# Re-timing of the attention loop: LayerNorm tails moved from GpSimd to VectorE, PSUM evacuation shifted to later slots, new hold estimates in the bank planner

A Trainium2 kernel in raw Bass, reviewed for correctness before it was run.

## The reference

~~~python
import numpy as np
import jax
import jax.numpy as jnp
def _softmax(x, axis=-1):
    return jax.nn.softmax(x, axis=axis)
def _gelu(x):
    return jax.nn.gelu(x, approximate=True)
def _silu(x):
    return jax.nn.silu(x)
def _sigmoid(x):
    return jax.nn.sigmoid(x)
def _layernorm(x, axis=-1, eps=1e-05):
    m = jnp.mean(x, axis=axis, keepdims=True)
    v = jnp.var(x, axis=axis, keepdims=True)
    return (x - m) / jnp.sqrt(v + eps)
def _scatter_add(tgt, idx, src, axis=0):
    return tgt.at[idx].add(src)
def _segment_sum(src, seg, n):
    return jax.ops.segment_sum(src, seg, n)
kernel_name = 'mk_sandwich_d1_jaxref_r4_6669b2'
def setup_inputs(seed: int=0):
    np.random.seed(seed)
    _w = jnp.asarray
    def _L0_attn_setup():
        import math
        import jax, jax.numpy as jnp
        import numpy as np
        B, S, D, H, DH = (2, 512, 256, 16, 64)
        INNER = H * DH
        def _l2norm(t):
            n = jnp.linalg.norm(t, axis=-1, keepdims=True)
            return t / jnp.maximum(n, 1e-12)
        key = jax.random.key(seed)
        k0, k1, k2, k3 = jax.random.split(key, 4)
        x = jax.random.normal(k0, (B, S, D), dtype=jnp.float32)
        w_q = jax.random.normal(k1, (D, INNER), dtype=jnp.float32) * 0.02
        w_kv = jax.random.normal(k2, (D, 2 * INNER), dtype=jnp.float32) * 0.02
        w_out = jax.random.normal(k3, (INNER, D), dtype=jnp.float32) * 0.02
        b_out = jnp.zeros((D,), dtype=jnp.float32)
        scale_init = -math.log(math.log2(S ** 2 - S))
        scale = jnp.full((1, H, 1, 1), scale_init, dtype=jnp.float32)
        return {'x': x, 'w_q': w_q, 'w_kv': w_kv, 'w_out': w_out, 'b_out': b_out, 'scale': scale}
    _L0_attn_in = _L0_attn_setup()
    def _L0_ffn_setup():
        import jax, jax.numpy as jnp
        import numpy as np
        D_IN, D_HID = (256, 1024)
        def _ternary(key, shape):
            return jax.random.randint(key, shape, -1, 2).astype(jnp.float32)
        def _tlin(x, w, s):
            return jnp.einsum('bsi,oi->bso', x, w) * s
        key = jax.random.key(seed)
        ks = jax.random.split(key, 12)
        inv = lambda fan: 1.0 / np.sqrt(fan).astype(np.float32)
        return {'x': jax.random.normal(ks[0], (4, 512, D_IN), dtype=jnp.float32), 'w1_w': _ternary(ks[1], (D_HID, D_IN)), 'w1_s': jax.random.uniform(ks[2], (D_HID,), dtype=jnp.float32) * inv(D_IN), 'w2_w': _ternary(ks[3], (D_HID, D_IN)), 'w2_s': jax.random.uniform(ks[4], (D_HID,), dtype=jnp.float32) * inv(D_IN), 'h1_w': _ternary(ks[5], (D_HID, D_HID)), 'h1_s': jax.random.uniform(ks[6], (D_HID,), dtype=jnp.float32) * inv(D_HID), 'h2_w': _ternary(ks[7], (D_HID, D_HID)), 'h2_s': jax.random.uniform(ks[8], (D_HID,), dtype=jnp.float32) * inv(D_HID), 'w3_w': _ternary(ks[9], (D_IN, D_HID)), 'w3_s': jax.random.uniform(ks[10], (D_IN,), dtype=jnp.float32) * inv(D_HID)}
    _L0_ffn_in = _L0_ffn_setup()
    _d = {'L0_attn_x': _L0_attn_in['x'], 'L0_attn_w_q': _L0_attn_in['w_q'], 'L0_attn_w_kv': _L0_attn_in['w_kv'], 'L0_attn_w_out': _L0_attn_in['w_out'], 'L0_attn_b_out': _L0_attn_in['b_out'], 'L0_attn_scale': _L0_attn_in['scale'], 'L0_ffn_w1_w': _L0_ffn_in['w1_w'], 'L0_ffn_w1_s': _L0_ffn_in['w1_s'], 'L0_ffn_w2_w': _L0_ffn_in['w2_w'], 'L0_ffn_w2_s': _L0_ffn_in['w2_s'], 'L0_ffn_h1_w': _L0_ffn_in['h1_w'], 'L0_ffn_h1_s': _L0_ffn_in['h1_s'], 'L0_ffn_h2_w': _L0_ffn_in['h2_w'], 'L0_ffn_h2_s': _L0_ffn_in['h2_s'], 'L0_ffn_w3_w': _L0_ffn_in['w3_w'], 'L0_ffn_w3_s': _L0_ffn_in['w3_s']}
    _x0 = _d['L0_attn_x']
    _d['L0_attn_x'] = jax.random.normal(jax.random.fold_in(jax.random.key(seed), 1), (8, 512, 256), dtype=_x0.dtype)
    del _x0
    return _d
def reference(L0_attn_x, L0_attn_w_q, L0_attn_w_kv, L0_attn_w_out, L0_attn_b_out, L0_attn_scale, L0_ffn_w1_w, L0_ffn_w1_s, L0_ffn_w2_w, L0_ffn_w2_s, L0_ffn_h1_w, L0_ffn_h1_s, L0_ffn_h2_w, L0_ffn_h2_s, L0_ffn_w3_w, L0_ffn_w3_s):
    def _L0_attn_ref(x, w_q, w_kv, w_out, b_out, scale):
        import math
        import jax, jax.numpy as jnp
        import numpy as np
        B, S, D, H, DH = (2, 512, 256, 16, 64)
        INNER = H * DH
        def _l2norm(t):
            n = jnp.linalg.norm(t, axis=-1, keepdims=True)
            return t / jnp.maximum(n, 1e-12)
        b, s, _ = x.shape
        h = scale.shape[1]
        q = (x @ w_q).reshape(b, s, h, -1).transpose(0, 2, 1, 3)
        kv = x @ w_kv
        k, v = jnp.split(kv, 2, axis=-1)
        k = k.reshape(b, s, h, -1).transpose(0, 2, 1, 3)
        v = v.reshape(b, s, h, -1).transpose(0, 2, 1, 3)
        q = _l2norm(q) * jnp.exp(scale)
        k = _l2norm(k)
        sim = jnp.einsum('bhid,bhjd->bhij', q, k)
        attn = jax.nn.softmax(sim, axis=-1)
        out = jnp.einsum('bhij,bhjd->bhid', attn, v)
        out = out.transpose(0, 2, 1, 3).reshape(b, s, h * out.shape[-1])
        return out @ w_out + b_out
    def _L0_ffn_ref(x, w1_w, w1_s, w2_w, w2_s, h1_w, h1_s, h2_w, h2_s, w3_w, w3_s):
        import jax, jax.numpy as jnp
        import numpy as np
        D_IN, D_HID = (256, 1024)
        def _ternary(key, shape):
            return jax.random.randint(key, shape, -1, 2).astype(jnp.float32)
        def _tlin(x, w, s):
            return jnp.einsum('bsi,oi->bso', x, w) * s
        h = jax.nn.silu(_tlin(x, w1_w, w1_s)) * _tlin(x, w2_w, w2_s)
        h = jax.nn.gelu(_tlin(h, h1_w, h1_s), approximate=False)
        h = jax.nn.gelu(_tlin(h, h2_w, h2_s), approximate=False)
        return _tlin(h, w3_w, w3_s)
    x = L0_attn_x
    x = x + _layernorm(_L0_attn_ref(_layernorm(x, axis=-1), L0_attn_w_q, L0_attn_w_kv, L0_attn_w_out, L0_attn_b_out, L0_attn_scale), axis=-1)
    x = x + _layernorm(_L0_ffn_ref(_layernorm(x, axis=-1), L0_ffn_w1_w, L0_ffn_w1_s, L0_ffn_w2_w, L0_ffn_w2_s, L0_ffn_h1_w, L0_ffn_h1_s, L0_ffn_h2_w, L0_ffn_h2_s, L0_ffn_w3_w, L0_ffn_w3_s), axis=-1)
    return x
_drawn_inputs = setup_inputs
def setup_inputs(seed=0):
    import zlib
    import numpy as np
    out = dict(_drawn_inputs(seed))
    spreads = {'L0_attn_b_out': (0.0, 0.1), 'L0_attn_scale': (-2.8902151584625244, 0.2)}
    factors = {}
    for name, (base, spread) in spreads.items():
        noise = np.random.default_rng([zlib.crc32(name.encode()), seed]).standard_normal(out[name].shape)
        drawn = base * np.exp(spread * noise) if base else spread * noise
        out[name] = jnp.asarray(drawn.astype(out[name].dtype))
    for name, factor in factors.items():
        out[name] = (out[name] * factor).astype(out[name].dtype)
    return out
~~~

## The kernel before

This version passed the check below.

Parts that the change does not touch are left out, as marked.

~~~python
import concourse.bass as bass
from concourse import mybir
from contextlib import ExitStack
import numpy as np
B, S, D, H, DH = 8, 512, 256, 16, 64
HP = H // 2
NT = S // 128
HID = 1024
KH = HID // 128
EPS = 1e-5
TINY = 1e-24
TOP = 80.0
NG = B * H
NP = B * HP
NQ = B * 4
NU = 2 * NG
SLOTS = NU + 13
HEAD = NU + 2
FLAG_AT = (NU - 2, NU + 7)
f32, f32r, i32 = mybir.dt.float32, mybir.dt.float32r, mybir.dt.int32
ALU, ACT, AX = mybir.AluOpType, mybir.ActivationFunctionType, mybir.AxisListType
class Queue:
    def __init__(self, engine, sems):
        self.e, self.sems, self.seen = engine, sems, {}
    def wait_ge(self, name, value):
        if value > self.seen.get(name, 0):
            self.e.wait_ge(self.sems[name], value)
            self.seen[name] = value
class Semaphores(dict):
    def __init__(self, nc, ctx):
        super().__init__()
        self.nc, self.ctx = nc, ctx
    def __missing__(self, name):
        self[name] = self.ctx.enter_context(self.nc.semaphore("s_" + name))
        return self[name]
WPOS = {0: 1, 1: 2, 2: 3, 3: 4, 7: 5, 4: 6, 5: 7, 6: 8}
WQ = {0: 2, 1: 4, 2: 7, 3: 8}
WO_ALL = 12
def slot(i):
    g, c = divmod(i, 2)
    return g, c, g // H, i % 8, i < NU
def tiles_of(i):
    todo = {6: [(i // 8 + 2, 0)], 0: [(i // 8 + 1, 1)], 1: [(i // 8 + 1, 2)], 2: [(i // 8 + 1, 3)]}.get(i % 8, [])
    return [NT * Q + t for Q, t in todo if Q < NQ]
def values_of(i):
    Q = i // 8 + 1
    return 2 * Q + i % 8 - 3 if i % 8 in (3, 4) and Q < NQ else None
def pair_of(i):
    n = 2 * (i // 8) + {0: 1, 5: 2}.get(i % 8, NP)
    return n if n < NP else None
def quad_of(i):
    n = (i - 15) // 8
    return n if i % 8 == 7 and 0 <= n < NQ else None
def bank_plan():
    order = [(u, -2) for u in [("x", 0), ("x", 1)] + [("qk", t) for t in range(NT)]]
    order += [(u, -1) for u in [("v", 0), ("Tk", 0), ("Tq", 0), ("v", 1), ("qk", NT)]]
    for i in range(SLOTS):
        b = slot(i)[2]
        order += [(("qk", u), i) for u in tiles_of(i)]
        if values_of(i) is not None:
            order.append((("v", values_of(i)), i))
        if pair_of(i) is not None:
            order += [(("Tk", pair_of(i)), i), (("Tq", pair_of(i)), i)]
        if quad_of(i) is not None:
            order += [(("y", 2 * quad_of(i)), i), (("y", 2 * quad_of(i) + 1), i)]
        if b + 1 < B and i % 32 in (19, 20):
            order.append((("x", 2 * (b + 1) + i % 32 - 19), i))
        if i == NU - 3:
            order += [(("x3", 0), i), (("x3", 1), i)]
        if i in FLAG_AT:
            order.append((("flag", FLAG_AT.index(i)), i))
    order += [(("flag", 2), SLOTS), (("flag", 3), SLOTS)]
    order += [(("x3", n), SLOTS + n) for n in range(2, 2 * B)]
    plan, last, free = {}, {}, {0: -3, 1: -3, 2: -3}
    for n, (user, i) in enumerate(order):
        bank = user[1] % 2 if user[0] == "x3" else 2 if i == SLOTS else min(free, key=free.get)
        plan[user] = bank, last.get(bank)
        last[bank], free[bank] = user, i + n / len(order) + {"qk": 1, "x": 1.5}.get(user[0], 0)
    return plan
PLAN = bank_plan()
def wait_bank(q, user):
    bank, before = PLAN[user]
    if before is not None:
        kind, n = before
        if kind == "x":
            q.wait_ge("xh", n + 1)
            q.wait_ge("xl", n + 1)
        elif kind == "qk":
            q.wait_ge("qkn", n + 1)
        elif kind == "v":
            q.wait_ge("vh", 2 * (n + 1))
            q.wait_ge("vl", 2 * (n + 1))
        elif kind == "Tq":
            q.wait_ge("thq", n + 1)
            q.wait_ge("tlq", n + 1)
        elif kind == "Tk":
            q.wait_ge("thk", n + 1)
            q.wait_ge("tlk", n + 1)
        elif kind == "y":
            q.wait_ge("yb", n + 1)
        elif kind == "flag":
            q.wait_ge("flag", n + 1)
        elif kind == "x3":
# ... lines 104 to 106 left out
def free0(q):
    q.wait_ge("v", 4 * 4 * B)
    q.wait_ge("qk", NQ * NT)
def free1(q):
    free0(q)
    q.wait_ge("Tq", NP)
    q.wait_ge("Tk", NP)
def free2(q):
    q.wait_ge("pv", NU)
    q.wait_ge("ph", NU)
    q.wait_ge("pl", NU)
    q.wait_ge("ssum", NQ * NT)
def free3(q):
    q.wait_ge("out", 2 * NQ)
    q.wait_ge("ona", NP)
    q.wait_ge("onb", NP)
    q.wait_ge("nl", NP)
def free4(q):
    q.wait_ge("x1r", NT * B)
FIRST = {0: 0, 1: 4, 2: 12, 3: 20}
COUNT = {0: 4, 1: 8, 2: 8, 3: 2}
PIECES = 22
def layer_of(n):
    return 0 if n < 4 else 1 if n < 12 else 2 if n < 20 else 3
def copy_at(i):
    n, r = divmod(i - 10, 8)
    return n if r == 0 and 0 <= n < PIECES else None
LOAD_AT = (NU - 10, NU - 8) + tuple(range(NU - 6, NU + 13))
COUNT_AT = (NU - 7, NU - 5, NU - 3, NU - 2) + tuple(range(NU, NU + 8))
def load_at(i):
    return LOAD_AT.index(i) if i in LOAD_AT else None
def count_at(i):
    return COUNT_AT.index(i) if i in COUNT_AT else None
MS = ((0, 1), (2,), (3,), (4,), (5,), (6,), (7,))
def grp(b, n, m):
    return 32 * b + (2 * m + 2 if n == 0 else 8 + 8 * n + m + 1)
def hcount(b, n, m):
    return 24 * b + 8 * n + m + 1
def wait_last(q, b, n):
    if n == 0:
        q.wait_ge("w3", NT * b)
    else:
        q.wait_ge("grp", grp(b, n - 1, KH - 1))
def sync_program(q, M):
    e, S = q.e, q.sems
    stage = M.stage
    def load_x(b):
        if b:
            q.wait_ge("xT", 2 * b)
        e.dma_start(M.xt[:, :, :], M.x[b]).then_inc(S["x"], 16)
    def load_wo(k):
        if k >= 2:
            q.wait_ge("wh", 9 + k - 2)
            q.wait_ge("wl", 9 + k - 2)
        e.dma_start(M.ostage[k % 2], M.wout[:, 2 * k:2 * k + 2, :]).then_inc(S[f"wldo{k}"], 16)
    def stack(n, odd):
        g, own = 2 * n + odd, slice(64 * odd, 64 * odd + 64)
        to = M.stack[:, g % 3, :, :].bitcast(f32)
        for name in ("thk", "thq", "tlk", "tlq"):
            q.wait_ge(name, n + 1)
# ... lines 167 to 186 left out
    def load_xr(b):
        q.wait_ge("x1", 16 * b)
        q.wait_ge("wh", WO_ALL)
        q.wait_ge("wl", WO_ALL)
        e.dma_start(M.xr[:, :, :], M.x[b]).then_inc(S["xr"], 16)
    def store_x1(b):
        q.wait_ge("x1r", NT * b + NT)
        e.dma_start(M.x1[b], M.xr[:, :, :]).then_inc(S["x1"], 16)
    def load_xv(b):
        if b >= 2:
            q.wait_ge(f"store{b % 2}", 16 * (b // 2))
        q.wait_ge("x1", 16 * (b + 1))
        free0(q)
        e.dma_start(M.xv[:, b % 2, :, :], M.x1[b]).then_inc(S[f"x1{b % 2}"], 16)
    load_x(0)
    for n in range(8):
        e.dma_start(stage[n], M.wqkv[:, n % 2, n // 2, :]).then_inc(S[f"wld{n}"], 16)
    for k in range(2):
        load_wo(k)
    for name, dst, src in M.constants:
        e.dma_start(dst, src).then_inc(S["cst"], 16)
    for odd in (0, 1):
        stack(0, odd)
    for i in range(SLOTS):
        g, c, b, r, live = slot(i)
        i32_, pb = i % 32, i // 32 - 1
        if i in (5, 6):
            load_wo(i - 3)
        if i % 2 == 0 and 0 <= i // 2 - 2 < NG:
            take_sums(i // 2 - 2)
        if i % 4 == 0 and 0 <= i // 4 - 2 < NP:
            spread_rec(i // 4 - 2)
        if pair_of(i) is not None:
            stack(pair_of(i), 0)
        if i and pair_of(i - 1) is not None:
            stack(pair_of(i - 1), 1)
        if i % 4 == 3 and 0 <= i // 4 - 1 < NP:
            store_rec(i // 4 - 1)
        if i - NU == 10:
            store_x1(B - 1)
        if 0 <= pb < B - 1 and i32_ == 15:
            store_x1(pb)
        if b + 1 < B and i32_ == 0:
            load_x(b + 1)
        if live and i32_ == 18:
            load_xr(b)
        if i == NU - 11:
            load_xv(0)
    free4(q)
    e.dma_start(M.s3b[:, :], M.s3).then_inc(S["s3"], 16)
    for b in range(1, B):
        load_xv(b)
def pool_program(q, M):
    e, S = q.e, q.sems
    e.memset(M.ident[:, :], 0.0).then_inc(S["c0"])
    e.memset(M.half[:, :], -0.5).then_inc(S["c0"])
    e.memset(M.ones[:, :], 1.0).then_inc(S["one"])
    for part, value in enumerate((1.0, 0.0)):
        e.memset(M.V[:, :, part, 64:65].bitcast(f32), value).then_inc(S["vc"])
    q.wait_ge("c0", 2)
    e.affine_select(out=M.ident[:, :], in_=M.ident[:, :], compare_op=ALU.not_equal, fill=1.0, base=0,
                    pattern=[[-1, 128]], channel_multiplier=1).then_inc(S["c1"])
    q.wait_ge("vc", 2)
    q.wait_ge("c1", 1)
    e.memset(M.stack[64:128, :, 2, :].bitcast(f32), 0.0).then_inc(S["tz"])
    q.wait_ge("tz", 1)
    def norm_root(b):
        q.wait_ge("ve", b + 1)
        e.tensor_tensor(M.rd[:, :], M.ve[:, :], M.half[:, 0:NT], ALU.pow).then_inc(S["rd"])
    def head_root(u):
        ss, rs, qd = M.ss[:, u % 2, :], M.rs[:, u % 2, :], (u // NT) % 4
        q.wait_ge("ssum", u + 1)
        e.tensor_scalar_max(ss, ss, TINY).then_inc(S["smax"])
        q.wait_ge("smax", u + 1)
        q.wait_ge("qkn", u - 1)
        e.tensor_tensor(rs, ss, M.half[:, :], ALU.pow).then_inc(S["rs"])
        q.wait_ge("rs", u + 1)
        q.wait_ge("eq", 3)
        e.tensor_tensor(rs, rs, M.eq[:, qd, :, :, :].rearrange("p b c d -> p (b c d)"), ALU.mult).then_inc(S["rq"])
    def normal_even(n):
        q.wait_ge("nl", n - 1)
        q.wait_ge(f"rb{n % 2}", 16 * (n // 2 + 1))
        q.wait_ge("ev", 2 * n + 1)
        e.tensor_tensor(M.on[0:64, n % 2, :], M.Ev[0:64, (2 * n) % 4, :], M.Rb[0:64, n % 2, :],
                        ALU.mult).then_inc(S["onb"])
    def o_high(n):
        q.wait_ge("ona", n + 1)
        q.wait_ge("onb", n + 1)
        q.wait_ge("out", 2 * (n // 2) - 2)
        e.tensor_copy(M.nh[:, n % 2, :], M.on[:, n % 2, :]).then_inc(S["nh"])
    def o_low(n):
        q.wait_ge("nh", n + 1)
        e.tensor_tensor(M.nl[:, n % 2, :], M.on[:, n % 2, :], M.nh[:, n % 2, :].bitcast(f32),
                        ALU.subtract).then_inc(S["nl"])
    def ln1b(b, t):
        q.wait_ge("rd", b + 1)
        e.tensor_scalar(M.xt[:, t, :], M.xt[:, t, :], M.mv[:, t, 0:1], M.rd[:, t:t + 1],
                        ALU.subtract, ALU.mult).then_inc(S["xn"])
    def finish2(b, t):
        q.wait_ge("rd2", b + 1)
        e.tensor_scalar(M.y[:, t, :], M.y[:, t, :], M.mv2[:, t, 0:1], M.rd2[:, t:t + 1],
                        ALU.subtract, ALU.mult).then_inc(S["yn"])
        q.wait_ge("yn", NT * b + t + 1)
        q.wait_ge("xr", 16 * (b + 1))
        e.tensor_tensor(M.xr[:, t, :], M.xr[:, t, :], M.y[:, t, :], ALU.add).then_inc(S["x1r"])
    def out_root(b):
        q.wait_ge("ve2", b + 1)
        e.tensor_tensor(M.rd2[:, :], M.ve2[:, :], M.half[:, 0:NT], ALU.pow).then_inc(S["rd2"])
    def norm_root3(b):
        q.wait_ge("ve3", b + 1)
        e.tensor_tensor(M.rd[:, :], M.ve[:, :], M.half[:, 0:NT], ALU.pow).then_inc(S["rd3"])
    def out_root4(b):
        q.wait_ge("ve4", b + 1)
        e.tensor_tensor(M.rd2[:, :], M.ve2[:, :], M.half[:, 0:NT], ALU.pow).then_inc(S["rd4"])
    def store(b):
        q.wait_ge("x2", NT * b + NT)
        e.dma_start(M.out[b], M.xv[:, b % 2, :, :]).then_inc(S[f"store{b % 2}"], 16)
    norm_root(0)
    for t in range(NT):
        ln1b(0, t)
    for t in range(NT + 1):
        head_root(t)
    for i in range(SLOTS):
        g, c, b, r, live = slot(i)
        i32_, pb = i % 32, i // 32 - 1
        if i % 4 == 2 and 0 <= i // 4 - 2 < NP:
            normal_even(i // 4 - 2)
            o_high(i // 4 - 2)
            o_low(i // 4 - 2)
        for u in tiles_of(i):
            head_root(u)
        if i - NU == 8:
            out_root(B - 1)
        if i - NU == 9:
            for t in range(NT):
                finish2(B - 1, t)
        if 0 <= pb < B - 1:
            if i32_ == 11:
                out_root(pb)
            if i32_ in (12, 13):
                finish2(pb, 2 * (i32_ - 12))
                finish2(pb, 2 * (i32_ - 12) + 1)
        if b + 1 < B:
            if i32_ == 7:
                norm_root(b + 1)
            if i32_ == 15:
                for t in range(NT):
                    ln1b(b + 1, t)
        if i == NU - 7:
            norm_root3(0)
    for b in range(B):
        for n in range(3):
            for m in range(KH):
                if n == 1:
                    if b and m == NT - 1:
                        out_root4(b - 1)
                    elif b and m == KH - 1:
                        store(b - 1)
                if n == 2 and b + 1 < B and m == 2:
                    norm_root3(b + 1)
    out_root4(B - 1)
    store(B - 1)
    q.wait_ge(f"store{B % 2}", 16 * (B // 2))
    q.wait_ge(f"store{(B - 1) % 2}", 16 * (B // 2))
def act_program(q, M):
    e, S = q.e, q.sems
    e.dma_start(M.bb[:, :], M.bout).then_inc(S["bb"], 16)
    e.dma_start(M.es[:, :], M.scale).then_inc(S["sc"], 16)
    q.wait_ge("sc", 16)
    e.activation(M.es[:, :], M.es[:, :], ACT.Exp).then_inc(S["es"])
    def x_high(b, k):
        bank = PLAN["x", 2 * b + k][0]
        q.wait_ge("xT", 2 * b + k + 1)
# ... lines 360 to 368 left out
    def square(u):
        bank = PLAN["qk", u][0]
        q.wait_ge("qk", u + 1)
        q.wait_ge("ssum", u)
        e.activation(M.sq[:, :], M.G[bank][:, :], ACT.Square).then_inc(S["sq"])
# ... lines 374 to 379 left out
    def turn_high(n, j):
        bank = PLAN["Tk" if j else "Tq", n][0]
        q.wait_ge("Tk" if j else "Tq", n + 1)
        wait_stacked(q, n - 1)
        e.activation(M.turned[:, 1 if j else 2, :], M.G[bank][:, :], ACT.Copy).then_inc(S["thk" if j else "thq"])
# ... lines 385 to 449 left out
    for i in range(SLOTS):
        g, c, b, r, live = slot(i)
        if copy_at(i) is not None:
            copy_piece(copy_at(i))
        if b + 1 < B and i % 32 == 21:
# ... lines 455 to 462 left out
        if i in (5, 6, 12, 13):
            split_wo(i - 5 if i < 7 else i - 10)
        for u in tiles_of(i):
            square(u)
        if values_of(i) is not None:
            v_high(values_of(i))
        if pair_of(i) is not None:
            turn_high(pair_of(i), 1)
            turn_high(pair_of(i), 0)
        if b + 1 < B and i % 32 == 21:
            x_high(b + 1, 1)
        if HEAD <= i < HEAD + 7:
            for m in MS[i - HEAD]:
                gate(0, 0, m)
                high0(0, m)
        if load_at(i) is not None:
            load_piece(load_at(i))
        if i == NU - 3:
            x3_high(0)
    for b in range(B):
# ... lines 483 to 501 left out
        for odd in range(2):
            for part in range(2):
                q.wait_ge(f"k{n % 2}{odd}{part}", 16 * (n // 2 + 1))
def vector_program(q, M):
    e, S = q.e, q.sems
    e.memset(M.eq[:, :, :, :, :].rearrange("p a b c d -> p (a b c d)"), 1.0).then_inc(S["eq"])
    q.wait_ge("es", 1)
    for j in range(2):
        q.wait_ge("eq", 1)
        e.tensor_copy(M.eq[:, :, j, 0, :], M.es[:, :].rearrange("p (a b d) -> p a b d", a=4, b=2)[:, :, j, :]
                      ).then_inc(S["eq"])
    e.tensor_scalar(M.sh[:, :], M.es[:, :], -1.0, TOP, ALU.mult, ALU.add).then_inc(S["sh"])
    q.wait_ge("sh", 1)
    e.tensor_scalar_min(M.sh[:, :], M.sh[:, :], 0.0).then_inc(S["sh"])
    def stats(src, t, st, mv, name, n):
        e.bn_stats(st[:, t, :], src).then_inc(S[name + "a"])
        q.wait_ge(name + "a", n)
        e.bn_aggr(mv[:, t, :], st[:, t, :]).then_inc(S[name + "b"])
    def ln1(b, t):
        q.wait_ge("x", 16 * (b + 1))
        q.wait_ge("xn", NT * b)
        stats(M.xt[:, t, :], t, M.st, M.mv, "ln1", NT * b + t + 1)
        if t == NT - 1:
            q.wait_ge("ln1b", NT * b + NT)
            e.tensor_scalar_add(M.ve[:, :], M.mv[:, :, 1], EPS).then_inc(S["ve"])
    def x_low(b, k):
        bank = PLAN["x", 2 * b + k][0]
        q.wait_ge("xh", 2 * b + k + 1)
        q.wait_ge("v", 16 * b)
        e.tensor_tensor(M.xl[:, k, :], M.G[bank][:, :], M.xh[:, k, :].bitcast(f32), ALU.subtract).then_inc(S["xl"])
    def split_w(n):
        qd, k = divmod(n, 2)
        q.wait_ge("wh", WPOS[n])
        e.tensor_tensor(M.wl[:, k, qd, :], M.stage[n], M.wh[:, k, qd, :].bitcast(f32),
                        ALU.subtract).then_inc(S["wl"])
    def split_wo(k):
        o = slice(2 * k, 2 * k + 2)
        q.wait_ge("wh", 9 + k)
        e.tensor_tensor(M.ol[:, o, :], M.ostage[k % 2], M.oh[:, o, :].bitcast(f32), ALU.subtract).then_inc(S["wl"])
    def head_sums(u):
        q.wait_ge("sq", u + 1)
        q.wait_ge("rs", u - 1)
        e.reduce_sum(M.ss[:, u % 2, :], M.sq[:, :].rearrange("p (h d) -> p h d", d=DH), AX.X).then_inc(S["ssum"])
    def head_scale(u):
        Q, t = divmod(u, NT)
        bank = PLAN["qk", u][0]
        r = M.rs[:, u % 2, :].unsqueeze(2).to_broadcast([128, 8, DH])
        q.wait_ge("rq", u + 1)
        q.wait_ge("Tq", 2 * Q - 2)
        q.wait_ge("Tk", 2 * Q - 2)
        e.tensor_tensor(M.qk[:, Q % 2, t, :].rearrange("p (h d) -> p h d", d=DH),
                        M.G[bank][:, :].rearrange("p (h d) -> p h d", d=DH), r, ALU.mult).then_inc(S["qkn"])
    def v_low(n):
        bank = PLAN["v", n][0]
        q.wait_ge("vh", 2 * n + 2)
        q.wait_ge("pv", 8 * (n // 2 - 1))
        for src, hi, lo in M.v_move(bank, n):
            e.tensor_tensor(lo, src, hi.bitcast(f32), ALU.subtract).then_inc(S["vl"])
    def turn_low(n, j):
        bank = PLAN["Tk" if j else "Tq", n][0]
        q.wait_ge("thk" if j else "thq", n + 1)
        wait_stacked(q, n - 1)
        high, low = (1, 0) if j else (2, 3)
        e.tensor_tensor(M.turned[:, low, :], M.G[bank][:, :], M.turned[:, high, :].bitcast(f32), ALU.subtract
                        ).then_inc(S["tlk" if j else "tlq"])
    def p_low(u):
        q.wait_ge("ph", u + 1)
        q.wait_ge("pv", u - 2)
        e.tensor_tensor(M.Pl[:, u % 3, :], M.P[:, u % 2, :], M.Ph[:, u % 3, :].bitcast(f32),
                        ALU.subtract).then_inc(S["pl"])
    def invert(n):
        for odd in range(2):
            q.wait_ge(f"dp{n % 2}{odd}", 16 * (n // 2 + 1))
        if n >= 2:
            q.wait_ge(f"rw{n % 2}", 16 * (n // 2))
        e.reciprocal(M.Rp[:, n % 2, :], M.Dp[:, n % 2, :]).then_inc(S["rp"])
    def normal_odd(n):
        q.wait_ge("nl", n - 1)
        q.wait_ge(f"rb{n % 2}", 16 * (n // 2 + 1))
        q.wait_ge("ev", 2 * n + 2)
        e.tensor_tensor(M.on[64:128, n % 2, :], M.Ev[64:128, (2 * n + 1) % 4, :], M.Rb[64:128, n % 2, :],
                        ALU.mult).then_inc(S["ona"])
    def add_part(Q, half):
        n = 2 * Q + half
        y = M.y[:, 2 * half:2 * half + 2, :]
        q.wait_ge("out", n + 1)
        if Q % 4 == 0:
            q.wait_ge("bb", 16)
            q.wait_ge("wl", WPOS[7])
            q.wait_ge("x1r", NT * (Q // 4))
        q.wait_ge("yb", n - 1)
        e.tensor_tensor(y, M.G[PLAN["y", n][0]][:, :].rearrange("p (a b) -> p a b", a=2),
                        y if Q % 4 else M.bb[:, :].unsqueeze(1).to_broadcast([128, 2, 256]), ALU.add).then_inc(S["yb"])
    def finish(b, t):
        q.wait_ge("yb", 8 * b + 7 + t // 2)
        stats(M.y[:, t, :], t, M.st2, M.mv2, "ln2", NT * b + t + 1)
        if t == NT - 1:
            q.wait_ge("ln2b", NT * b + NT)
            e.tensor_scalar_add(M.ve2[:, :], M.mv2[:, :, 1], EPS).then_inc(S["ve2"])
    def count_piece(n):
        layer = layer_of(n)
        q.wait_ge(f"f{n}", 16)
        q.wait_ge("cnt", n)
        words = M.flat_place[n].bitcast(mybir.dt.uint16)
        e.tensor_scalar(M.junk[:, :], words[:, 0:2048:2], 0.0, None, ALU.not_equal, ALU.add,
                        accum_out=M.cnt[:, n:n + 1]).then_inc(S["cnt"])
        if n + 1 == FIRST[layer] + COUNT[layer]:
            q.wait_ge("cnt", n + 1)
            e.reduce_sum(M.tot[:, layer:layer + 1], M.cnt[:, FIRST[layer]:n + 1], AX.X).then_inc(S["tot"])
    def flag(layer):
        q.wait_ge("fsum", layer + 1)
        bank = PLAN["flag", layer][0]
        e.tensor_copy(M.flag[:, layer:layer + 1], M.G[bank][:, 0:1]).then_inc(S["flag"])
    def norm3(b, t):
        q.wait_ge(f"x1{b % 2}", 16 * (b // 2 + 1))
        q.wait_ge("xn3", NT * b)
        stats(M.xv[:, b % 2, t, :], t, M.st, M.mv, "ln3", NT * b + t + 1)
        if t == NT - 1:
            q.wait_ge("ln3b", NT * b + NT)
            e.tensor_scalar_add(M.ve[:, :], M.mv[:, :, 1], EPS).then_inc(S["ve3"])
    def norm3b(b, t):
        q.wait_ge("rd3", b + 1)
        q.wait_ge("xT3", 2 * b)
        free1(q)
        e.tensor_scalar(M.xn[:, t, :], M.xv[:, b % 2, t, :], M.mv[:, t, 0:1], M.rd[:, t:t + 1],
                        ALU.subtract, ALU.mult).then_inc(S["xn3"])
    def x3_low(b):
        for k in range(2):
            bank = PLAN["x3", 2 * b + k][0]
            q.wait_ge("xh3", 2 * b + k + 1)
            e.tensor_tensor(M.xl3[:, k, :], M.TB[bank][:, :], M.xh3[:, k, :].bitcast(f32),
                            ALU.subtract).then_inc(S["xl3"])
    def gate(b, m):
        u = m % 2
# ... lines 636 to 638 left out
        e.scalar_tensor_tensor(out=M.hr[:, u, :], in0=M.FB[(2 * m + 1) % 4][:, :], scalar=M.sc["s2"][:, m:m + 1],
                               in1=M.gg[:, u, :], op0=ALU.mult, op1=ALU.mult).then_inc(S["ed"])
    def halves(b, n, m):
        dst = (b + n) % 2
# ... lines 643 to 649 left out
            e.tensor_copy(hi, raw).then_inc(S["hh"])
            q.wait_ge("hh", 16 * b + 8 * (n - 1) + m + 1)
        wait_last(q, b, n)
        (free3 if dst else free2)(q)
        e.tensor_tensor(lo, raw, hi.bitcast(f32), ALU.subtract).then_inc(S["hl"])
    def finish4(b, t):
        q.wait_ge("w3", NT * b + NT)
        q.wait_ge("s3", 16)
        q.wait_ge("x2", NT * b)
        free4(q)
        e.tensor_tensor(M.yf[:, t, :], M.WB[t // 2][:, (t % 2) * 256:(t % 2) * 256 + 256], M.s3b[:, :],
                        ALU.mult).then_inc(S["wy"])
        q.wait_ge("wy", NT * b + t + 1)
        stats(M.yf[:, t, :], t, M.st2, M.mv2, "ln4", NT * b + t + 1)
        if t == NT - 1:
            q.wait_ge("ln4b", NT * b + NT)
            e.tensor_scalar_add(M.ve2[:, :], M.mv2[:, :, 1], EPS).then_inc(S["ve4"])
    def finish4b(b, t):
        q.wait_ge("rd4", b + 1)
        e.tensor_scalar(M.yf[:, t, :], M.yf[:, t, :], M.mv2[:, t, 0:1], M.rd2[:, t:t + 1],
                        ALU.subtract, ALU.mult).then_inc(S["yn4"])
        q.wait_ge("yn4", NT * b + t + 1)
        e.tensor_tensor(M.xv[:, b % 2, t, :], M.xv[:, b % 2, t, :], M.yf[:, t, :], ALU.add).then_inc(S["x2"])
    for t in range(NT):
        ln1(0, t)
    x_low(0, 0)
    x_low(0, 1)
    split_w(0)
    split_w(1)
    for t in range(NT):
        if t:
            head_scale(t - 1)
        head_sums(t)
    head_scale(NT - 1)
    v_low(0)
    split_w(2)
    turn_low(0, 1)
    turn_low(0, 0)
    split_w(3)
    v_low(1)
    head_sums(NT)
    split_w(7)
    head_scale(NT)
    for i in range(SLOTS):
        g, c, b, r, live = slot(i)
        i32_, pb, tail, n = i % 32, i // 32 - 1, i - NU, i // 4 + 1
        if 0 <= i - 1 < NU:
            p_low(i - 1)
        if i < 3:
            split_w(4 + i)
        if i in (5, 6, 12, 13):
            split_wo(i - 5 if i < 7 else i - 10)
        if i % 4 == 3 and 0 <= n - 2 < NP:
            invert(n - 2)
        if i % 4 == 2 and 0 <= n - 3 < NP:
            normal_odd(n - 3)
        if b + 1 < B and i32_ in (21, 22):
            x_low(b + 1, i32_ - 21)
        if tail == 8:
            for t in range(NT):
                finish(B - 1, t)
        if 0 <= pb < B - 1:
            for t in {8: (0,), 9: (1, 2), 11: (3,)}.get(i32_, ()):
                finish(pb, t)
        if b + 1 < B:
            for t in {3: (0,), 4: (1, 2), 6: (3,)}.get(i32_, ()):
                ln1(b + 1, t)
        for u in tiles_of(i - 1) if i else []:
            head_scale(u)
        for u in tiles_of(i):
            head_sums(u)
        if values_of(i) is not None:
            v_low(values_of(i))
        if pair_of(i) is not None:
            turn_low(pair_of(i), 1)
            turn_low(pair_of(i), 0)
        if quad_of(i) is not None:
            add_part(quad_of(i), 0)
            add_part(quad_of(i), 1)
        if HEAD <= i < HEAD + 7:
            for m in MS[i - HEAD]:
                gate(0, m)
                halves(0, 0, m)
        if count_at(i) is not None:
            count_piece(count_at(i))
        if i in FLAG_AT:
            flag(FLAG_AT.index(i))
        if i in (NU - 9, NU - 8):
            norm3(0, 2 * (i - NU + 9))
            norm3(0, 2 * (i - NU + 9) + 1)
        if i in (NU - 6, NU - 5):
            norm3b(0, 2 * (i - NU + 6))
            norm3b(0, 2 * (i - NU + 6) + 1)
        if i == NU - 3:
            x3_low(0)
    for b in range(B):
        for n in range(3):
            if n == 0 and b == 0:
                continue
            for m in range(KH):
                if n == 0 and m == KH - 1:
                    halves(b, n, m - 1)
                if n == 0:
                    gate(b, m)
# ... lines 754 to 782 left out
def tensor_program(q, M):
    e, S = q.e, q.sems
    def x_turn(b, k):
        bank = wait_bank(q, ("x", 2 * b + k))
        q.wait_ge("xn", NT * b + NT)
        q.wait_ge("c1", 1)
        for t in range(NT):
            d = e.transpose(M.G[bank][:, t * 128:(t + 1) * 128], M.xt[:, t, k * 128:(k + 1) * 128], M.ident[:, :])
        d.then_inc(S["xT"])
    def project(t, qd, c0, c1, ps):
# ... lines 793 to 799 left out
    def qk_tile(u):
        b, qd, t = u // (4 * NT), u // NT % 4, u % NT
        bank = wait_bank(q, ("qk", u))
        q.wait_ge("xh", 2 * b + 2)
        q.wait_ge("xl", 2 * b + 2)
        q.wait_ge("wh", WQ[qd])
        q.wait_ge("wl", WQ[qd])
        project(t, qd, 0, 512, M.G[bank][:, :]).then_inc(S["qk"])
    def v_tiles(n):
        b, qd, half = n // 8, n // 2 % 4, n % 2
# ... lines 810 to 815 left out
    def turn(n, j):
        bank = wait_bank(q, ("Tk" if j else "Tq", n))
        q.wait_ge("qkn", NT * (n // 2 + 1))
        o = (n % 2) * 256 + j * 128
        for t in range(NT):
            d = e.transpose(M.G[bank][:, t * 128:(t + 1) * 128], M.qk[:, (n // 2) % 2, t, o:o + 128],
                            M.ident[:, :])
        d.then_inc(S["Tk" if j else "Tq"])
    def scores(i):
        g, c = divmod(i, 2)
# ... lines 826 to 830 left out
        for j in range(2):
            ps = M.SB[i % 2][:, j * 512:j * 512 + 512]
            key = M.stack[:, k, 0, (2 * c + j) * 128:(2 * c + j + 1) * 128]
            e.matmul(ps, key, M.stack[:, k, 1, :], start=True, stop=False)
            d = e.matmul(ps, key, M.stack[:, k, 2, :], start=False, stop=True)
        d.then_inc(S["s"])
    def values(u):
        g, c = divmod(u, 2)
        Q = g // 4
# ... lines 840 to 865 left out
    def turn3(b):
        for k in range(2):
            bank = wait_bank(q, ("x3", 2 * b + k))
            q.wait_ge("xn3", NT * b + NT)
            for t in range(NT):
                d = e.transpose(M.TB[bank][:, t * 128:(t + 1) * 128], M.xn[:, t, k * 128:(k + 1) * 128],
                                M.ident[:, :])
            d.then_inc(S["xT3"])
    def wait_group(b, n, m):
# ... lines 875 to 879 left out
        elif n == 0:
            q.wait_ge("exp", NU - 1 + m)
        elif m >= 4:
            q.wait_ge("ea", hcount(b, n, m - 4))
# ... lines 884 to 967 left out
    for i in range(SLOTS):
        g, c, b, r, live = slot(i)
        if live:
            scores(i)
        if 0 <= i - 2 < NU:
            values(i - 2)
        for u in tiles_of(i):
            qk_tile(u)
        if values_of(i) is not None:
            v_tiles(values_of(i))
        if pair_of(i) is not None:
            turn(pair_of(i), 1)
            turn(pair_of(i), 0)
        if quad_of(i) is not None:
            outp(quad_of(i), 0)
            outp(quad_of(i), 1)
        if b + 1 < B and i % 32 in (19, 20):
            x_turn(b + 1, i % 32 - 19)
        if i == NU - 3:
            turn3(0)
        if HEAD <= i < HEAD + 7:
            groups(0, 0, MS[i - HEAD])
        if i in FLAG_AT:
            flag_sum(FLAG_AT.index(i))
    for b in range(B):
        for n in range(3):
# ... lines 994 to 1012 left out
def attention_memory(M, sb):
    M.wh = sb("wh", [128, 2, 4, 768], f32r)
    M.wl = sb("wl", [128, 2, 4, 768], f32r)
    M.xt = sb("xt", [128, NT, 256], f32)
    M.xh = sb("xh", [128, 2, 512], f32r)
    M.xl = sb("xl", [128, 2, 512], f32r)
    M.qk = sb("qk", [128, 2, NT, 512], f32)
    M.sq = sb("sq", [128, 512], f32)
    M.V = sb("V", [128, 2 * NT * 2, 2, 129], f32r)
    M.turned = sb("turned", [128, 4, 512], f32r)
    M.stack = sb("stack", [128, 3, 3, 512], f32r)
    M.P = sb("P", [128, 2, 1024], f32)
    M.Ph = sb("Ph", [128, 3, 1024], f32r)
# ... lines 1026 to 1032 left out
    M.y = sb("y", [128, NT, 256], f32)
    M.xr = sb("xr", [128, NT, 256], f32)
    M.bb = sb("bb", [128, 256], f32)
    M.es = sb("es", [128, H], f32)
# ... lines 1037 to 1043 left out
    M.stage = ([M.P[:, i, 0:768] for i in range(2)] + [flat[:, i * 768:(i + 1) * 768] for i in range(5)]
               + [M.y[:, :, :].rearrange("p a b -> p (a b)")[:, 0:768]])
    M.ostage = [M.xr[:, 0:2, :], M.xr[:, 2:4, :]]
def feed_forward_memory(M, sb):
    M.f1 = sb("f1", [128, 2, HID], f32r)
    M.f2 = sb("f2", [128, 2, HID], f32r)
    M.f3 = sb("f3", [128, KH, HID], f32r)
    M.xv = sb("xv", [128, 2, NT, D], f32)
    M.xn = sb("xn", [128, NT, D], f32)
    M.xh3 = sb("xh2", [128, 2, 512], f32r)
    M.xl3 = sb("xl2", [128, 2, 512], f32r)
# ... lines 1055 to 1065 left out
def build(nc, x, wqkv, wout, bout, scale, w1, w2, h1, h2, w3, s1, s2, t1, t2, s3, out):
    M = Memory()
    M.x, M.wqkv, M.wout, M.bout, M.scale, M.s3, M.out = x, wqkv, wout, bout, scale, s3, out
    M.rows = nc.dram_tensor("rows", (NP, 128, 8), f32, kind="Internal").ap()
    M.x1 = nc.dram_tensor("x1", (B, 128, NT, 256), f32, kind="Internal").ap()
    raw = [nc.dram_tensor(name, s, f32, kind="Internal").ap() for name, s in (
        ("raw1", (128, 2, HID)), ("raw2", (128, 2, HID)), ("raw3", (128, KH, HID)), ("raw4", (128, KH, HID)),
        ("raw5", (128, KH, D)))]
    with ExitStack() as ctx:
        sems = Semaphores(nc, ctx)
        def on(stack):
            return lambda name, shape, dt: stack.enter_context(nc.sbuf_tensor(name, shape, dt))
        M.SB = [ctx.enter_context(nc.psum_tensor(f"pair{i}", [128, 1024], f32)) for i in range(2)]
        M.G = [ctx.enter_context(nc.psum_tensor(f"bank{i}", [128, 512], f32)) for i in range(3)]
        M.OB = ctx.enter_context(nc.psum_tensor("bank3", [128, 512], f32))
# ... lines 1081 to 1088 left out
        M.constants = [(n, M.sc[n][:, :], a) for n, a in (("s1", s1), ("s2", s2), ("t1", t1), ("t2", t2))]
        M.st, M.mv = sb("st3", [128, NT, 6], f32), sb("mv3", [128, NT, 2], f32)
        M.ve, M.rd = sb("ve3", [128, NT], f32), sb("rd3", [128, NT], f32)
        M.st2, M.mv2 = sb("st4", [128, NT, 6], f32), sb("mv4", [128, NT, 2], f32)
        M.ve2, M.rd2 = sb("ve4", [128, NT], f32), sb("rd4", [128, NT], f32)
        with ExitStack() as a:
            attention_memory(M, on(a))
# ... lines 1096 to 1122 left out
def kernel(**inputs):
# ... lines 1124 to 1130 left out
    wv = g["attn_w_kv"][:, H * DH:].reshape(D, 4, 256)
    qk = np.stack([wq, wk], axis=3).reshape(D, 4, 512)
    wqkv = np.concatenate([qk, wv], axis=2).reshape(2, 128, 4, 768).transpose(1, 0, 2, 3)
    def rows(w):
        return c(w.reshape(-1, 128, w.shape[1]).transpose(1, 0, 2))
# ... lines 1136 to 1150 left out
    args = [nc.dram_tensor("in_" + k, a.shape, mybir.dt.from_np(a.dtype), kind="ExternalInput").ap()
            for k, a in arrays.items()]
    o = nc.dram_tensor("out_0", (B, 128, NT, D), mybir.dt.float32, kind="ExternalOutput").ap()
# ... lines 1154 to 1158 left out
~~~

## The change

The change takes elementwise LayerNorm work (`ln1b`, `finish2`) off GpSimd and gives it to VectorE. VectorE's evacuation work (`head_sums`, `head_scale`, `turn_low`, `v_low`, `add_part`) now runs one slot later, so that it meets results that are already finished. The planner's `HOLD` table states how long each kind of user now keeps one of the three shared PSUM banks, and `min(free)` spreads users accordingly. Weight counting, flags, the stack DMAs and the `x1` store are shifted to match.

~~~diff
--- before.py
+++ after.py
@@ -15,9 +15,9 @@
 NQ = B * 4
 NU = 2 * NG
 SLOTS = NU + 13
 HEAD = NU + 2
-FLAG_AT = (NU - 2, NU + 7)
+FLAG_AT = (NU + 1, NU + 8)
 f32, f32r, i32 = mybir.dt.float32, mybir.dt.float32r, mybir.dt.int32
 ALU, ACT, AX = mybir.AluOpType, mybir.ActivationFunctionType, mybir.AxisListType
 class Queue:
     def __init__(self, engine, sems):
@@ -50,8 +50,9 @@
     return n if n < NP else None
 def quad_of(i):
     n = (i - 15) // 8
     return n if i % 8 == 7 and 0 <= n < NQ else None
+HOLD = {"qk": 2.6, "Tk": 1.5, "Tq": 1.9, "v": 1.7, "y": 1.5, "x": 2.5}
 def bank_plan():
     order = [(u, -2) for u in [("x", 0), ("x", 1)] + [("qk", t) for t in range(NT)]]
     order += [(u, -1) for u in [("v", 0), ("Tk", 0), ("Tq", 0), ("v", 1), ("qk", NT)]]
     for i in range(SLOTS):
@@ -74,9 +75,9 @@
     plan, last, free = {}, {}, {0: -3, 1: -3, 2: -3}
     for n, (user, i) in enumerate(order):
         bank = user[1] % 2 if user[0] == "x3" else 2 if i == SLOTS else min(free, key=free.get)
         plan[user] = bank, last.get(bank)
-        last[bank], free[bank] = user, i + n / len(order) + {"qk": 1, "x": 1.5}.get(user[0], 0)
+        last[bank], free[bank] = user, i + n / len(order) + HOLD.get(user[0], 1)
     return plan
 PLAN = bank_plan()
 def wait_bank(q, user):
     bank, before = PLAN[user]
@@ -131,9 +132,9 @@
 def copy_at(i):
     n, r = divmod(i - 10, 8)
     return n if r == 0 and 0 <= n < PIECES else None
 LOAD_AT = (NU - 10, NU - 8) + tuple(range(NU - 6, NU + 13))
-COUNT_AT = (NU - 7, NU - 5, NU - 3, NU - 2) + tuple(range(NU, NU + 8))
+COUNT_AT = (NU - 6, NU - 4, NU - 2, NU - 1) + tuple(range(NU, NU + 8))
 def load_at(i):
     return LOAD_AT.index(i) if i in LOAD_AT else None
 def count_at(i):
     return COUNT_AT.index(i) if i in COUNT_AT else None
@@ -215,17 +216,16 @@
         if i % 2 == 0 and 0 <= i // 2 - 2 < NG:
             take_sums(i // 2 - 2)
         if i % 4 == 0 and 0 <= i // 4 - 2 < NP:
             spread_rec(i // 4 - 2)
-        if pair_of(i) is not None:
-            stack(pair_of(i), 0)
         if i and pair_of(i - 1) is not None:
+            stack(pair_of(i - 1), 0)
             stack(pair_of(i - 1), 1)
         if i % 4 == 3 and 0 <= i // 4 - 1 < NP:
             store_rec(i // 4 - 1)
         if i - NU == 10:
             store_x1(B - 1)
-        if 0 <= pb < B - 1 and i32_ == 15:
+        if 0 <= pb < B - 1 and i32_ == 16:
             store_x1(pb)
         if b + 1 < B and i32_ == 0:
             load_x(b + 1)
         if live and i32_ == 18:
@@ -277,19 +277,8 @@
     def o_low(n):
         q.wait_ge("nh", n + 1)
         e.tensor_tensor(M.nl[:, n % 2, :], M.on[:, n % 2, :], M.nh[:, n % 2, :].bitcast(f32),
                         ALU.subtract).then_inc(S["nl"])
-    def ln1b(b, t):
-        q.wait_ge("rd", b + 1)
-        e.tensor_scalar(M.xt[:, t, :], M.xt[:, t, :], M.mv[:, t, 0:1], M.rd[:, t:t + 1],
-                        ALU.subtract, ALU.mult).then_inc(S["xn"])
-    def finish2(b, t):
-        q.wait_ge("rd2", b + 1)
-        e.tensor_scalar(M.y[:, t, :], M.y[:, t, :], M.mv2[:, t, 0:1], M.rd2[:, t:t + 1],
-                        ALU.subtract, ALU.mult).then_inc(S["yn"])
-        q.wait_ge("yn", NT * b + t + 1)
-        q.wait_ge("xr", 16 * (b + 1))
-        e.tensor_tensor(M.xr[:, t, :], M.xr[:, t, :], M.y[:, t, :], ALU.add).then_inc(S["x1r"])
     def out_root(b):
         q.wait_ge("ve2", b + 1)
         e.tensor_tensor(M.rd2[:, :], M.ve2[:, :], M.half[:, 0:NT], ALU.pow).then_inc(S["rd2"])
     def norm_root3(b):
@@ -301,38 +290,30 @@
     def store(b):
         q.wait_ge("x2", NT * b + NT)
         e.dma_start(M.out[b], M.xv[:, b % 2, :, :]).then_inc(S[f"store{b % 2}"], 16)
     norm_root(0)
-    for t in range(NT):
-        ln1b(0, t)
     for t in range(NT + 1):
         head_root(t)
     for i in range(SLOTS):
         g, c, b, r, live = slot(i)
         i32_, pb = i % 32, i // 32 - 1
         if i % 4 == 2 and 0 <= i // 4 - 2 < NP:
             normal_even(i // 4 - 2)
+        if i % 8 == 6 and 0 <= i // 4 - 2 < NP:
             o_high(i // 4 - 2)
             o_low(i // 4 - 2)
-        for u in tiles_of(i):
+        if i % 8 == 3 and 0 <= i // 4 - 2 < NP:
+            o_high(i // 4 - 2)
+        for u in tiles_of(i - 1) if i else []:
             head_root(u)
+        if i % 8 == 4 and 0 <= i // 4 - 3 < NP:
+            o_low(i // 4 - 3)
         if i - NU == 8:
             out_root(B - 1)
-        if i - NU == 9:
-            for t in range(NT):
-                finish2(B - 1, t)
-        if 0 <= pb < B - 1:
-            if i32_ == 11:
-                out_root(pb)
-            if i32_ in (12, 13):
-                finish2(pb, 2 * (i32_ - 12))
-                finish2(pb, 2 * (i32_ - 12) + 1)
-        if b + 1 < B:
-            if i32_ == 7:
-                norm_root(b + 1)
-            if i32_ == 15:
-                for t in range(NT):
-                    ln1b(b + 1, t)
+        if 0 <= pb < B - 1 and i32_ == 12:
+            out_root(pb)
+        if b + 1 < B and i32_ == 5:
+            norm_root(b + 1)
         if i == NU - 7:
             norm_root3(0)
     for b in range(B):
         for n in range(3):
@@ -523,8 +504,12 @@
         stats(M.xt[:, t, :], t, M.st, M.mv, "ln1", NT * b + t + 1)
         if t == NT - 1:
             q.wait_ge("ln1b", NT * b + NT)
             e.tensor_scalar_add(M.ve[:, :], M.mv[:, :, 1], EPS).then_inc(S["ve"])
+    def ln1b(b, t):
+        q.wait_ge("rd", b + 1)
+        e.tensor_scalar(M.xt[:, t, :], M.xt[:, t, :], M.mv[:, t, 0:1], M.rd[:, t:t + 1],
+                        ALU.subtract, ALU.mult).then_inc(S["xn"])
     def x_low(b, k):
         bank = PLAN["x", 2 * b + k][0]
         q.wait_ge("xh", 2 * b + k + 1)
         q.wait_ge("v", 16 * b)
@@ -597,8 +582,15 @@
         stats(M.y[:, t, :], t, M.st2, M.mv2, "ln2", NT * b + t + 1)
         if t == NT - 1:
             q.wait_ge("ln2b", NT * b + NT)
             e.tensor_scalar_add(M.ve2[:, :], M.mv2[:, :, 1], EPS).then_inc(S["ve2"])
+    def finish2(b, t):
+        q.wait_ge("rd2", b + 1)
+        e.tensor_scalar(M.y[:, t, :], M.y[:, t, :], M.mv2[:, t, 0:1], M.rd2[:, t:t + 1],
+                        ALU.subtract, ALU.mult).then_inc(S["yn"])
+        q.wait_ge("yn", NT * b + t + 1)
+        q.wait_ge("xr", 16 * (b + 1))
+        e.tensor_tensor(M.xr[:, t, :], M.xr[:, t, :], M.y[:, t, :], ALU.add).then_inc(S["x1r"])
     def count_piece(n):
         layer = layer_of(n)
         q.wait_ge(f"f{n}", 16)
         q.wait_ge("cnt", n)
@@ -671,8 +663,10 @@
         q.wait_ge("yn4", NT * b + t + 1)
         e.tensor_tensor(M.xv[:, b % 2, t, :], M.xv[:, b % 2, t, :], M.yf[:, t, :], ALU.add).then_inc(S["x2"])
     for t in range(NT):
         ln1(0, t)
+    for t in range(NT):
+        ln1b(0, t)
     x_low(0, 0)
     x_low(0, 1)
     split_w(0)
     split_w(1)
@@ -698,35 +692,48 @@
         if i < 3:
             split_w(4 + i)
         if i in (5, 6, 12, 13):
             split_wo(i - 5 if i < 7 else i - 10)
+        if b + 1 < B and i32_ == 22:
+            x_low(b + 1, 1)
         if i % 4 == 3 and 0 <= n - 2 < NP:
             invert(n - 2)
-        if i % 4 == 2 and 0 <= n - 3 < NP:
+        if i % 8 == 6 and 0 <= n - 3 < NP:
             normal_odd(n - 3)
-        if b + 1 < B and i32_ in (21, 22):
-            x_low(b + 1, i32_ - 21)
+        if i and quad_of(i - 1) is not None:
+            add_part(quad_of(i - 1), 0)
+            add_part(quad_of(i - 1), 1)
+        for u in tiles_of(i - 2) if i > 1 else []:
+            head_scale(u)
+        if i and pair_of(i - 1) is not None:
+            turn_low(pair_of(i - 1), 1)
+        for u in tiles_of(i - 1) if i else []:
+            head_sums(u)
+        if i and pair_of(i - 1) is not None:
+            turn_low(pair_of(i - 1), 0)
+        if i and values_of(i - 1) is not None:
+            v_low(values_of(i - 1))
+        if i % 8 == 2 and 0 <= n - 3 < NP:
+            normal_odd(n - 3)
+        if b + 1 < B and i32_ == 21:
+            x_low(b + 1, 0)
         if tail == 8:
             for t in range(NT):
                 finish(B - 1, t)
+        if tail == 9:
+            for t in range(NT):
+                finish2(B - 1, t)
         if 0 <= pb < B - 1:
-            for t in {8: (0,), 9: (1, 2), 11: (3,)}.get(i32_, ()):
+            for t in {8: (0, 1), 9: (2,), 10: (3,)}.get(i32_, ()):
                 finish(pb, t)
+            for t in {13: (0,), 15: (1, 2, 3)}.get(i32_, ()):
+                finish2(pb, t)
         if b + 1 < B:
-            for t in {3: (0,), 4: (1, 2), 6: (3,)}.get(i32_, ()):
+            for t in {3: (0, 1), 4: (2,), 5: (3,)}.get(i32_, ()):
                 ln1(b + 1, t)
-        for u in tiles_of(i - 1) if i else []:
-            head_scale(u)
-        for u in tiles_of(i):
-            head_sums(u)
-        if values_of(i) is not None:
-            v_low(values_of(i))
-        if pair_of(i) is not None:
-            turn_low(pair_of(i), 1)
-            turn_low(pair_of(i), 0)
-        if quad_of(i) is not None:
-            add_part(quad_of(i), 0)
-            add_part(quad_of(i), 1)
+            if i32_ == 7:
+                for t in range(NT):
+                    ln1b(b + 1, t)
         if HEAD <= i < HEAD + 7:
             for m in MS[i - HEAD]:
                 gate(0, m)
                 halves(0, 0, m)
~~~

## The check

The check is the build for the chip, then a run in the instruction-level simulator with its race detector on. The run must end, and the outputs must be finite and agree with the reference within bounds. The ways it can end:

A. it passes
B. a data race: two accesses to the same memory (SBUF, PSUM or DRAM) that nothing orders, a PSUM bank conflict among them
C. a semaphore race: a wait that different increments can meet, or an increment or clear that is not ordered with a wait and can change what the wait sees
D. deadlock or hang: instructions wait on each other for ever, whether the build finds the cycle, the simulator stops, or the run times out
E. NaN or inf turns up in an output or on the way
F. wrong values: finite, but they differ from the reference by more than the check allows
G. a read of memory that was never written or still holds another tile's data, or an access out of bounds
H. the build refuses the kernel: no space, an operand or instruction that the hardware rules do not allow, or a check of the builder such as low-precision accumulation
I. the chip stops the program with an error

## The review, before the run

The largest risk is a wait cycle. TensorE blocks in `wait_bank` until the bank's earlier user is consumed, and that consumption now sits later in VectorE's program.

**Bank plan, worked out.** `order` has 420 entries, so the tie-break is n/420.
- Prologue: x0→0 (0.500), x1→1 (0.502), qk0→2 (0.605), qk1→0 (0.607), qk2→1 (0.610), qk3→2 (0.612).
- Then v0→0 (0.714), Tk0→1 (0.517), Tq0→1 (0.919), v1→2 (0.721), qk4→0 (1.624).
- Slot 0: qk5→2 (2.626), Tk1→1 (1.529). For Tq1 the banks stand at 1.624, 1.529 and 2.626, so Tq1 also takes bank 1, directly behind Tk1.

The old holds gave Tk1 bank 1 and Tq1 bank 2.

**Slot 0 traced.**
- TensorE issues `turn(1, 1)`. `turn(1, 0)` then waits in `wait_bank` for `thk` ≥ 2 and `tlk` ≥ 2.
- ScalarE, unchanged, runs `turn_high(pair_of(i), 1)` and then `turn_high(pair_of(i), 0)` in slot 0. The second waits for `Tq` ≥ 2, so ScalarE stops inside slot 0.
- VectorE formerly ran `turn_low(1, 1)` in slot 0. It is now `turn_low(pair_of(i - 1), 1)` in slot 1, behind `p_low(0)` and `split_w(5)`.
- `split_w(5)` waits for `wh` ≥ `WPOS[5]` = 7.

ScalarE's matching high split is in omitted lines. The order 0,1,2,3,7,4,5,6 in `WPOS` matches VectorE's prologue followed by `if i < 3: split_w(4 + i)`. ScalarE's visible `split_wo` condition copies VectorE's word for word. The seventh `wh` is therefore very probably ScalarE's slot 1.

That closes a loop: `turn(1, 0)` → `tlk` 2 → VectorE slot 1 `split_w(5)` → `wh` 7 → ScalarE slot 1 → ScalarE slot 0 `turn_high(1, 0)` → `Tq` 2 → `turn(1, 0)`. Each engine executes its waits in program order, so nothing can pass. `p_low(0)` would close the same loop if `ph` 1 were produced in ScalarE slot 1. The place escapes only if both `wh` 7 and `ph` 1 come before `turn_high(1, 0)`.

**Later slots.** The plan was followed through slot 26, and Tk and Tq get different banks from slot 5 on.
- Slot 8: Tq3 follows qk8, which VectorE slot 8 releases.
- Slot 16: qk13 and Tk5 follow y0 and y1, released by `add_part` in VectorE slot 16. Tq5 follows qk12, released there too.
- Slot 21: Tk6 follows x2, released by `x_low(1, 0)` in VectorE slot 21. Slot 22: qk16 follows x3, released at the head of slot 22.

From TensorE, all of these need only work that it has already issued.

**Checked and found safe.**
- `ln1b` on VectorE: `rd` ≥ b+1 follows `ve`, which follows `ln1b` ≥ NT·b+NT. `x_turn` waits for `xn`, and `load_x` for `xT`.
- `finish2`: waits for `rd2`, `yn` and `xr`. It runs in slots 13 and 15; `add_part` of the next batch waits for `x1r` and runs in slot 16.
- `store_x1(pb)` at slot 16 precedes `load_xr` at 18, which waits for `x1`.
- `add_part(4b+3)` precedes `finish(b, 0)` within slot 8; the last batch does the same at tail 8, with `finish2` at tail 9.
- `o_high`/`o_low`: even n at 4n+11 and 4n+12, odd n at 4n+10. Every n appears once and in order, and `nl` reaches 2Q+2 before `outp(Q)`.
- `head_root` at i+1 falls between `head_sums` at i+1 and `head_scale` at i+2. The `ss` and `rs` parities remain guarded by `rs` and `qkn`.
- Count 3 at NU−1 precedes flag 0 at NU+1; count 11 at NU+7 precedes flag 1 at NU+8.
- `xn`, `yn` and `x1r` each still have a single incrementing engine.
- Numerics, shapes and dtypes of the moved operations are unchanged.

Least trust: `Tk1` and `Tq1` sharing bank 1 in slot 0 while `turn_low` has moved to slot 1.

Chances: A 17%, B 5%, C 2%, D 70%, E 1%, F 2%, G 1%, H 1%, I 1%.

Forecast: D.

## The result

The version deadlocked.

~~~text
DeadlockException: Deadlock detected!
simulate(): machine quiescent with 39 timeline(s) still parked — deadlock:
  core 0 I-11625: parked on DeviceAcquire { device: Engine { engine: PE, component: WAIT_STAGE }, role: OTHER, parts: DeviceParts { mask: 65535, mode: 0 } }
  core 0 I-11625: parked on SemWait { wait: SyncWait { sync_type: semaphore, id: 114, ant_name: Some("s_tlk"), wait_mode: sem_ge_imm, wait_value: Some(2), wait_reg: None }, receive_overhead_ns: 29 }
  core 0 I-11626: parked on DeviceAcquire { device: Engine { engine: PE, component: WAIT_STAGE }, role: OTHER, parts: DeviceParts { mask: 65535, mode: 0 } }
  core 0 I-11627: parked on DeviceAcquire { device: Engine { engine: PE, component: WAIT_STAGE }, role: OTHER, parts: DeviceParts { mask: 65535, mode: 0 } }
  core 0 I-11628: parked on DeviceAcquire { device: Engine { engine: PE, component: WAIT_STAGE }, role: OTHER, parts: DeviceParts { mask: 65535, mode: 0 } }
  core 0 I-11629: parked on DeviceAcquire { device: Engine { engine: PE, component: WAIT_STAGE }, role: OTHER, parts: DeviceParts { mask: 65535, mode: 0 } }
  core 0 I-11630: parked on DeviceAcquire { device: Engine { engine: PE, component: WAIT_STAGE }, role: OTHER, parts: DeviceParts { mask: 65535, mode: 0 } }
  core 0 I-11631: parked on DeviceAcquire { device: Engine { engine: PE, component: WAIT_STAGE }, role: OTHER, parts: DeviceParts { mask: 65535, mode: 0 } }
  core 0 I-11632: parked on DeviceAcquire { device: Engine { engine: PE, component: WAIT_STAGE }, role: OTHER, parts: DeviceParts { mask: 65535, mode: 0 } }
  core 0 I-1463: parked on SemWait { wait: SyncWait { sync_type: semaphore, id: 159, ant_name: Some("s_ssum"), wait_mode: sem_ge_imm, wait_value: Some(6), wait_reg: None }, receive_overhead_ns: 35 }
  core 0 I-1465: parked on DeviceAcquire { device: Engine { engine: Pool, component: WAIT_STAGE }, role: OTHER, parts: DeviceParts { m
~~~

## The repair

A later version passed the same check. Against the failing version:

~~~diff
--- before.py
+++ after.py
@@ -70,19 +70,19 @@
             order += [(("x3", 0), i), (("x3", 1), i)]
         if i in FLAG_AT:
             order.append((("flag", FLAG_AT.index(i)), i))
     order += [(("flag", 2), SLOTS), (("flag", 3), SLOTS)]
     order += [(("x3", n), SLOTS + n) for n in range(2, 2 * B)]
     plan, last, free = {}, {}, {0: -3, 1: -3, 2: -3}
     for n, (user, i) in enumerate(order):
         bank = user[1] % 2 if user[0] == "x3" else 2 if i == SLOTS else min(free, key=free.get)
         plan[user] = bank, last.get(bank)
-        last[bank], free[bank] = user, i + n / len(order) + HOLD.get(user[0], 1)
+        last[bank], free[bank] = user, i + n / len(order) + (HOLD.get(user[0], 1) if i >= 0 else 0)
     return plan
 PLAN = bank_plan()
 def wait_bank(q, user):
     bank, before = PLAN[user]
     if before is not None:
         kind, n = before
         if kind == "x":
             q.wait_ge("xh", n + 1)
             q.wait_ge("xl", n + 1)
@@ -683,22 +683,18 @@
     v_low(1)
     head_sums(NT)
     split_w(7)
     head_scale(NT)
     for i in range(SLOTS):
         g, c, b, r, live = slot(i)
         i32_, pb, tail, n = i % 32, i // 32 - 1, i - NU, i // 4 + 1
         if 0 <= i - 1 < NU:
             p_low(i - 1)
-        if i < 3:
-            split_w(4 + i)
-        if i in (5, 6, 12, 13):
-            split_wo(i - 5 if i < 7 else i - 10)
         if b + 1 < B and i32_ == 22:
             x_low(b + 1, 1)
         if i % 4 == 3 and 0 <= n - 2 < NP:
             invert(n - 2)
         if i % 8 == 6 and 0 <= n - 3 < NP:
             normal_odd(n - 3)
         if i and quad_of(i - 1) is not None:
             add_part(quad_of(i - 1), 0)
             add_part(quad_of(i - 1), 1)
@@ -706,18 +702,22 @@
             head_scale(u)
         if i and pair_of(i - 1) is not None:
             turn_low(pair_of(i - 1), 1)
         for u in tiles_of(i - 1) if i else []:
             head_sums(u)
         if i and pair_of(i - 1) is not None:
             turn_low(pair_of(i - 1), 0)
         if i and values_of(i - 1) is not None:
             v_low(values_of(i - 1))
+        if i < 3:
+            split_w(4 + i)
+        if i in (5, 6, 12, 13):
+            split_wo(i - 5 if i < 7 else i - 10)
         if i % 8 == 2 and 0 <= n - 3 < NP:
             normal_odd(n - 3)
         if b + 1 < B and i32_ == 21:
             x_low(b + 1, 0)
         if tail == 8:
             for t in range(NT):
                 finish(B - 1, t)
         if tail == 9:
             for t in range(NT):
~~~

## Which parts matter

Each of these was run through the same check:

- only the part of the repair at lines 79 to 79 (from `last[bank], free[bank] = user, i + n / len(order) + HOLD.get(user[0], `) of the failing version: passed the check
- only the part of the repair at lines 692 to 695 (from `if i < 3:`) of the failing version: deadlocked, as before
- only the part of the repair at lines 715 to 715 (from `if i % 8 == 2 and 0 <= n - 3 < NP:`) of the failing version: failed with a data race ("RaceCondition: Single-core race (core 0) / WRITE(wl) without proper synchronization with prior op WRITE(wl) which is DVE instruction #42, but this WRITE is only synchronized with DVE instructions through #39. / Prior Instruction I-6763 : DVE TensorTensor wait:S[s_wh]>=6 out=[dt.float32r@wl_set+1536:[[6144, 128], [1, 768]]] in=[dt.float32@work_set+1536:[[4096, 128], [1, 768]], dt.float32@wh_set+1536:[[6144, 128], [1, 768]]] op=AluOpType.subtract  update:S[s_wl]++1")

## Why

The fault has two halves: the `HOLD` estimates are added to prologue users too, and `turn_low` now runs one slot later on VectorE.

**The plan.** Prologue users are entered at i = -2 and -1, and the failing line adds `HOLD.get(user[0], 1)` to them as to any other. With 420 entries in `order`, after qk5 takes bank 2 the free times are 1.624 (bank 0, qk4), 0.919 (bank 1, Tq0) and 2.626 (bank 2). Tk1 takes bank 1, giving 12/420 + 1.5 = 1.529. That is still the smallest, so Tq1 takes bank 1 as well, directly behind Tk1. The shared bank makes `turn(1, 0)` wait for `thk` and `tlk` ≥ 2.

**Code order and cycle.**
- TensorE, slot 0: `turn(1, 1)`, then `turn(1, 0)`, whose `wait_bank` asks for `thk`, then `tlk`. The tool shows PE parked on `s_tlk`, value 2. The earlier `thk` wait was therefore met, and ScalarE has finished `turn_high(1, 1)`.
- ScalarE, slot 0: its next step in that block is `turn_high(1, 0)`, which waits for `Tq` ≥ 2. Only `turn(1, 0)` can supply that.
- VectorE, slot 1: `p_low(0)`, `split_w(5)`, then `turn_low(1, 1)`, which would raise `tlk` to 2, then `head_sums(5)`. The tool also shows a wait for `ssum` ≥ 6, which fits GpSimd's `head_root(5)` in slot 1; `head_sums(5)` raises it, so it agrees with VectorE being held before that point.

`turn_low(1, 1)` cannot be held by its own waits: `thk` is 2, and ScalarE has already passed the same `wait_stacked(q, 0)`. VectorE is therefore held ahead of it. `p_low(0)` needs `ph` ≥ 1 and `split_w(5)` needs `wh` ≥ 7. If either comes from ScalarE after the blocked `turn_high(1, 0)`, the loop is closed.

**The repair.** Line 79 alone passed. It gives users with i < 0 a hold of 0. Counted out, qk5 still takes bank 2, Tk1 takes bank 0 behind v1, and Tq1 takes bank 1 behind qk4. VectorE releases both in its prologue, with `v_low(1)` and `head_scale(NT)`. `turn(1, 0)` no longer depends on `turn_low(1, 1)`. This removes the cycle rather than hiding it. The planner still has no rule against such a pairing in another plan.

The move of `split_w` and `split_wo` is not needed to pass. Without line 79 its two halves were run only apart, and neither run tests the move:
- Deleting lines 692–695 drops `split_w(4)` to `split_w(6)` and every `split_wo`. `wl` then stops at 5, while `qk_tile(8)` asks for `WQ[2]` = 7. That version must deadlock whatever the bank plan.
- Adding the lines at 715 without the deletion puts each of these splits into the program twice. The race report concerns `wl_set+1536`, which is k = 0, qd = 2, so `split_w(4)`, in slot 0. That comes before the blocked place in slot 1.

If the detector reports as instructions execute, the second run also shows `split_w(4)` got its `wh` ≥ 6. That leaves `p_low(0)` and `split_w(5)` as the candidates.

**Not settled.** The printed message is cut off before any VectorE wait, and ScalarE's splits and exponentials are in omitted lines. Which of `ph` 1 and `wh` 7 held VectorE is therefore open. Both hunks of the move together without line 79, and the later `turn_low` under the old planner, were not run.

## On a chip

Yes, it would hang: the engines run separate in-order programs that meet only at semaphores, and no engine can pass its wait. The Trainium skill page "Debugging Trainium Hangs" lists an unsatisfiable set of semaphore waits as a cause of a kernel hang, reported as an execute timeout; this was not run on a chip.

## The review in hindsight

The review was right, and its arithmetic decided it: "Tq1 also takes bank 1, directly behind Tk1". It then set the waiter in TensorE's slot 0 against the holder in VectorE's slot 1, "behind `p_low(0)` and `split_w(5)`". The tool's `s_tlk`, value 2, is exactly the wait it named.

The link from VectorE back to ScalarE went through `wh` 7, with `ph` 1 offered as the alternative. The shown evidence does not tell the two apart. The review said that this link rested on omitted lines and called it "very probably", which matches what can be known from the visible code.

Its plan was followed only through slot 26, so the later slots stayed unchecked. That did not matter here, because the failure comes first.

## What to carry to other kernels

When a planner assigns shared PSUM banks from time estimates, compute the assignment with real numbers and list the earlier user each `wait_bank` waits for, the prologue and first slots above all. When an evacuation is moved later in one engine's program, check for every bank whether its next user is issued by the producer before that evacuation. If so, look for anything ahead of the evacuation that depends, directly or through another engine, on what the blocked producer still has to issue. Estimates made for steady-state slots need not fit prologue entries that sit at one or two negative slot numbers; dropping them there was enough to pass here.
